# A change to a kernel

A Trainium2 kernel in Tile for eight cores. Each change is traced through the code before it is run; then its result is given, and at the end why.

## The inputs

From the reference program:

~~~python
kernel_name = 'mk_recurrent_d2_jaxref_r8_b607f4'
~~~

The reference program's inputs, by name, type and shape, before any split over the cores:

~~~text
L0_attn_x: bfloat16 [8, 512, 128]
L0_attn_w_qkv: bfloat16 [128, 384]
L0_attn_b_qkv: bfloat16 [384]
L0_attn_w_proj: bfloat16 [128, 128]
L0_attn_b_proj: bfloat16 [128]
L0_ffn_router_w: bfloat16 [128, 8]
L0_ffn_w1: bfloat16 [8, 128, 352]
L0_ffn_v1: bfloat16 [8, 128, 352]
L0_ffn_w2: bfloat16 [8, 352, 128]
L0_ffn_bias: bfloat16 [128]
L1_attn_Wq: bfloat16 [128, 128]
L1_attn_Wk: bfloat16 [128, 128]
L1_attn_Wv: bfloat16 [128, 128]
L1_attn_Wc: bfloat16 [128, 128]
L1_attn_Ltri: bfloat16 [16, 8, 8]
L1_ffn_Wr: bfloat16 [128, 8]
L1_ffn_br: bfloat16 [8]
L1_ffn_Wi: bfloat16 [8, 128, 512]
L1_ffn_bi: bfloat16 [8, 512]
L1_ffn_Wg: bfloat16 [8, 128, 512]
L1_ffn_bg: bfloat16 [8, 512]
L1_ffn_Wo: bfloat16 [8, 512, 128]
L1_ffn_bo: bfloat16 [8, 128]
L1_ffn_gamma: bfloat16 [8, 128]
L1_ffn_beta: bfloat16 [8, 128]
~~~

## The kernel

This version passes the check below. Parts that the changes do not touch are left out, as marked.

~~~python
import numpy as np
import concourse.tile as tile, concourse.bass as bass
from concourse import mybir
AF = mybir.ActivationFunctionType
ALU = mybir.AluOpType
AX = mybir.AxisListType
bf = mybir.dt.bfloat16
f16 = mybir.dt.float16
f32 = mybir.dt.float32
def input_shard_spec():
    return {"L0_attn_x": (("core_a", "core_b", "hbm"), None, None)}
def _consts():
    p = np.arange(128)
    ident = np.eye(128)
    blk = (p[:, None] // 8 == p[None, :] // 8) * 1.0
    low = blk * (p[None, :] % 8 <= p[:, None] % 8)
    r = p % 32
    nq = -1.0 * ((r >= 16) & (r < 24))
    nk = -1.0 * (((r >= 8) & (r < 16)) | (r == 24))
    causal = ((p[:, None] % 64) <= np.arange(64)[None, :]) * 1.0
    R = 2.0 * np.eye(128)
    R[:127, 127] = -2.0
    R[127] = 0.0
    one0 = np.zeros((128, 128))
    one0[0] = 1.0
    A = np.concatenate([ident, blk, low, np.diag(nq), np.diag(nk), causal, R, one0], 1)
    sel = np.stack([(r // 8 == i) * 1.0 for i in range(4)], 1)
    last = (p == 127) * 1.0
    B = np.concatenate([nq[:, None], nk[:, None], sel, 1.0 - last[:, None], last[:, None], (r == 24)[:, None] * 1.0], 1)
    return A.astype(np.float16), B.astype(np.float32)
PLAN = """
a.14:0 rt.0 rt.1 rt.2 a.2:1 rt.3 rt.5 rt.4 smm.5:0 rt.6 smm.0:1 rt.7 ga.2 rt.8 a.6:2 rt.9 vmax.0 ga.14 pv:0 ga.6 a.0:1 a.9:0 ga.0 vmax.5 a.10:2 smm.7:1
ga.9 a.17:1 ga.10 a.12:0 vmax.7 smm.6:0 ga.17 a.16:2 ga.12 pq.1.0:1 vmax.6 ga.16 wp.0.1 a.21:0 qh.1.0 a.20:2 rt.10 smm.3:1 ga.20 smm.4:0 rt.11 rt.12
QA.1.0 ga.21 a.1:2 wp.0.0 rt.13 vmax.4 a.13:0 ga.1 pq.1.1:1 ga.13 a.11:2 qh.1.1 vmax.3 a.8:0 smm.1:0 ga.11 wp.1.1 ga.8 a.4:2 vmax.1 smm.2:1 ga.4 fill:0
a.19:0 QA.1.1 a.18:2 ga.19 wp.2.1 rt.14 rt.15 smm.15:0 ga.18 rb vmax.2 rc:1 a.15:0 a.7:2 ga.15 rd VA ga.7 smm.9:1 wp.2.0 q2a.0:1 vmax.9 a.3:0 a.5:2
ga.3 ga.5 q2b.0 smm.14:1 vmax.15 tb0 st.0.1:0 st.0.11:1 rbp st.0.0:2 vmax.14 fill:3 fill:3 smm.10:0 exp.0.1 wp.1.0 exp.0.11 pq.2.0:0 vmax.10 exp.0.0
smm.8:1 st.0.2:1 st.0.3:2 qh.2.0 vmax.8 smm.11:0 exp.0.2 exp.0.3 fill:3 pq.2.1:1 QA.2.0 av.0.0:0 qh.2.1 xe.5 st.0.9:2 smm.12:1 vmax.11 st.0.8:0 exp.0.9
xe.2 exp.0.8 st.0.4:2 QA.2.1 smm.13:0 exp.0.4 st.0.5:0 vmax.13 st.0.10:1 wp.3.0 exp.0.5 fill:10 exp.0.10 st.0.7:2 fill:10 vmax.12 exp.0.7 fill:10
smm.16:0 st.0.15:0 st.0.14:1 st.0.6:2 exp.0.15 vmax.16 smm.21:1 wp.3.1 exp.0.6 q2a.1:0 exp.0.14 av.0.1 q2b.1 st.0.12:2 smm.20:0 vmax.21 st.0.13:1
st.1.2:0 av.0.2 exp.0.13 exp.1.2 vmax.20 st.1.3:1 fill:10 exp.0.12 xe.3 smm.18:1 st.1.10:0 exp.1.3 st.1.7:2 smm.17:0 exp.1.10 vmax.18 xe.1 st.1.6:1
av.0.3 exp.1.7 pq.3.0:0 avo_a.0 vmax.17 xe.0 exp.1.6 avo_b.0:2 qh.3.0 smm.19:1 st.1.15:1 avo_c.0 xe.4 smm.23:0 exp.1.15 QA.3.0 b.1:2 st.1.8:1 vmax.23
xe.6 bs.1 st.1.5:0 exp.1.8 pq.3.1:2 exp.1.5 vmax.19 h0.1 b.12:0 qh.3.1 b.0:1 QA.3.1 xe.7 st.1.1:0 smm.22:1 bs.0 vmax.22 exp.1.1 st.1.0:2 st.1.9:1 h0.0
exp.1.0 b.3:0 h0.12 exp.1.9 q2a.2:2 av.1.0:0 bs.3 smm.27:1 st.1.11:1 q2b.2 smm.31:0 h0.3 exp.1.11 st.1.4:0 vmax.27 st.2.8:2 exp.1.4 st.2.6:1 exp.2.6
av.1.1 vmax.31 st.2.2:0 smm.25:1 exp.2.8 st.2.0:1 av.1.2 exp.2.2 vmax.25 st.2.14:2 smm.24:0 exp.2.0 st.2.5:0 exp.2.14 b.2:1 vmax.24 exp.2.5 smm.30:1
st.2.12:2 bs.2 st.2.3:0 exp.2.12 vmax.30 b.5:1 h0.2 exp.2.3 b.4:2 st.1.12:0 smm.28:0 bs.4 smm.29:1 vmax.28 bs.5 st.2.7:2 h0.4 exp.1.12 st.1.13:1
exp.2.7 vmax.29 fill:11 h0.5 b.6:0 exp.1.13 st.2.4:2 bs.6 smm.26:0 st.2.10:1 b.18:1 exp.2.4 vmax.26 h0.6 exp.2.10 st.2.9:0 st.1.14:2 st.2.11:1 h0.18
b.20:0 exp.1.14 exp.2.11 av.1.3 h0.20 exp.2.9 q2a.3:2 st.2.1:1 avo_a.1 st.2.15:0 b.14:1 exp.2.1 q2b.3 exp.2.15 st.3.0:2 st.3.2:1 h0.14 av.2.0:0 exp.3.0
av.2.1 avo_b.1:0 exp.3.2 st.3.6:2 avo_c.1 st.3.5:1 exp.3.6 av.2.2 st.3.14:0 exp.3.5 st.3.15:2 b.16:0 exp.3.14 exp.3.15 st.3.7:1 st.3.8:0 h0.16 st.3.4:2
exp.3.8 b.10:1 exp.3.4 y.0:0 h0.10 exp.3.7 y.13 y.20 y.4 st.3.11:2 st.3.12:1 y.19 exp.3.12 y.10 exp.3.11 y.6 st.3.1:1 st.3.3:2 exp.3.1 y.11 y.3 exp.3.3
b.7:1 y.2 bs.7 st.2.13:2 y.12 exp.2.13 h0.7 st.3.9:1 y.5 exp.3.9 av.2.3 st.3.13:2 st.3.10:1 avo_a.2 y.14 exp.3.10 y.7 av.3.0:0 exp.3.13 av.3.1 tbl
av.3.2 av.3.3 b.9:1 b.8:2 bs.9 y.16 avo_a.3 h0.9 avo_b.2:1 y.21 bs.8 avo_c.2 y.15 y.17 avo_b.3:2 h0.8 y.9 avo_c.3 y.18 y.1 otr:1 y.8 otc yb th proj:2
gt sg x1
"""
def kernel(tc, ins, outs):
    nc = tc.nc
    V, S, G, P, SP = nc.vector, nc.scalar, nc.gpsimd, nc.tensor, nc.sync
    cn, cm = _consts()
    tcon = nc.inline_tensor(cn, name="tcon")
    tmask = nc.inline_tensor(cm, name="tmask")
    cscr = nc.dram_tensor("cscr", [8, 512], f16)
    MM = lambda out, lhsT, rhs, start=True, stop=True: P.matmul(out, lhsT=lhsT, rhs=rhs, start=start, stop=stop)
    AC = lambda out, lhsT, rhs, start, stop=True: P.matmul(out, lhsT=lhsT, rhs=rhs, start=start, stop=stop, skip_group_check=True)
    fl = lambda t: t.rearrange("p a b -> p (a b)")
    sb_cm = tc.sbuf_pool(name="sb", bufs=1)
    sb = sb_cm.__enter__()
    T = lambda shape, dt, name: sb.tile(shape, dt, name=name)
    sbw_cm = tc.sbuf_pool(name="sbw", bufs=2)
    sbw = sbw_cm.__enter__()
    x = T([128, 4, 128], bf, "x")
    SP.dma_start(out=x[:], in_=ins["L0_attn_x"].rearrange("b (p c) d -> p (b c) d", p=128))
    wqkv = T([128, 384], bf, "wqkv")
    S.dma_start(out=wqkv[:], in_=ins["L0_attn_w_qkv"][:, :])
    c16 = T([128, 960], f16, "c16")
    S.dma_start(out=c16[:], in_=tcon[:, :])
    ident, blk, low = c16[:, 0:128], c16[:, 128:256], c16[:, 256:384]
    dmask = (c16[:, 384:512], c16[:, 512:640])
    causal, R0, one0 = c16[:, 640:704], c16[:, 704:832], c16[:, 832:960]
    brow = T([128, 648], bf, "brow")
    V.memset(brow[:], 0.0)
    row = lambda k: ins[k].rearrange("(o f) -> o f", o=1)
    SP.dma_start(out=brow[0:1, 0:384], in_=row("L0_attn_b_qkv"))
    nmask = T([128, 9], f32, "nmask")
    S.dma_start(out=nmask[:], in_=tmask[:, :])
    rw = T([128, 16], bf, "rw")
    SP.dma_start(out=rw[:, 0:8], in_=ins["L0_ffn_router_w"][:, :])
    w1 = T([128, 2816], bf, "w1")
    v1 = T([128, 2816], bf, "v1")
    w2 = T([128, 22, 128], bf, "w2")
    SP.dma_start(out=w1[:].rearrange("d (e f) -> d e f", e=8), in_=ins["L0_ffn_w1"].rearrange("e d f -> d e f"))
    SP.dma_start(out=v1[:].rearrange("d (e f) -> d e f", e=8), in_=ins["L0_ffn_v1"].rearrange("e d f -> d e f"))
    SP.dma_start(out=brow[0:1, 384:512], in_=row("L0_attn_b_proj"))
    SP.dma_start(out=brow[0:1, 512:640], in_=row("L0_ffn_bias"))
    SP.dma_start(out=brow[0:1, 640:648], in_=row("L1_ffn_br"))
    SP.dma_start(out=w2[:], in_=ins["L0_ffn_w2"].rearrange("e f d -> (e f) d").rearrange("(j p) d -> p j d", p=128))
    wproj = T([128, 128], bf, "wproj")
    SP.dma_start(out=wproj[:], in_=ins["L0_attn_w_proj"][:, :])
    ET = mybir.EngineType
    ms = tc.manual_schedule(engines={ET.PE, ET.DVE, ET.Activation, ET.Pool})
    ms.__enter__()
    identb = T([128, 128], bf, "identb")
    wqp = T([128, 2, 4, 4, 32], bf, "wqp")
    nhalf = T([128, 8], f32, "nhalf")
    S.preload_act_table(AF.Gelu)
    ones = T([128, 512], bf, "ones")
    V.memset(ones[:], 1.0)
    G.memset(nhalf[:], -0.5)
    G.memset(wqp[:], 0.0)
    bqp = T([128, 4, 4, 32], bf, "bqp")
    V.memset(bqp[:], 0.0)
    wps_cm = tc.psum_pool(name="psw", bufs=1)
    wps = wps_cm.__enter__()
    warm_ps = wps.tile([128, 512], f32, name="warm")
    def warm(n):
        for _ in range(n):
            MM(warm_ps[:], ones[:, 0:128], ones[:])
    warm(14)
    def layernorm(src, name, gap=None):
        st = T([128, 4, 6], f32, name + "st")
        mv = T([128, 4, 2], f32, name + "mv")
        for c in range(4):
            V.bn_stats(st[:, c, :], src[:, c, :])
        for c in range(4):
            V.bn_aggr(mv[:, c, :], st[:, c, :])
        ve = T([128, 4], f32, name + "ve")
        V.tensor_scalar(ve[:], mv[:, :, 1], 1e-5, None, op0=ALU.add)
        rs = T([128, 4], f32, name + "rs")
        G.tensor_tensor(rs[:], ve[:], nhalf[:, 0:4], op=ALU.pow)
        if gap is not None:
            gap()
        return mv, rs
    def router_logits(pool_tile, xTh, xTl, rwap, brap):
        for c in range(4):
            sl = slice(128 * c, 128 * c + 128)
            MM(pool_tile[:, c, :], xTh[:, sl], rwap, True, False)
            if brap is not None:
                MM(pool_tile[:, c, :], one0, brap, False, False)
            MM(pool_tile[:, c, :], xTl[:, sl], rwap, False, True)
    B8 = lambda a: a[:].unsqueeze(2).to_broadcast([128, 4, 8])
    BIG = [128, 4, 8]
    def top2(lg_ps, name):
        lg = T(BIG, f32, name + "lg")
        V.tensor_copy(lg[:], lg_ps[:])
        m1 = T([128, 4], f32, name + "m1")
        V.tensor_reduce(m1[:], lg[:], axis=AX.X, op=ALU.max)
        ls = T(BIG, f32, name + "ls")
        V.tensor_tensor(ls[:], lg[:], B8(m1), op=ALU.subtract)
        eq = T(BIG, f32, name + "eq")
        V.tensor_scalar(eq[:], ls[:], 0.0, None, op0=ALU.is_ge)
        l2 = T(BIG, f32, name + "l2")
        V.scalar_tensor_tensor(l2[:], eq[:], -1e30, ls[:], op0=ALU.mult, op1=ALU.add)
        m2 = T([128, 4], f32, name + "m2")
        V.tensor_reduce(m2[:], l2[:], axis=AX.X, op=ALU.max)
        mk = T(BIG, f32, name + "mk")
        V.tensor_tensor(mk[:], ls[:], B8(m2), op=ALU.is_ge)
        return ls, eq, mk, m2
    l0_cm = tc.sbuf_pool(name="l0", bufs=1)
    l0 = l0_cm.__enter__()
    T0 = lambda shape, dt, name: l0.tile(shape, dt, name=name)
    xT0 = T0([128, 512], f16, "xT0")
    xL0 = T0([128, 512], f16, "xL0")
    QA = T0([128, 4, 512], bf, "QA")
    KA = T0([128, 4, 512], bf, "KA")
    VA = T0([128, 4, 16, 32], f16, "VA")
    cb = T0([128, 8, 512], f16, "cb")
    xe = T0([128, 8, 512], f16, "xe")
    ga = T0([128, 22, 512], f16, "ga")
    h0 = T0([128, 22, 512], f16, "h0")
    mpad = T0([128, 4, 4, 128], bf, "mpad")
    Oa = T0([128, 4, 16, 8], f16, "Oa")
    G.memset(mpad[:, 0], 0.0)
    x1 = T([128, 4, 128], f32, "x1")
    mv0, rs0 = layernorm(x, "a", lambda: [V.tensor_copy(wqp[:, k, :, :, 8 * r : 8 * r + 8], wqkv[:, 128 * k : 128 * k + 128].rearrange("p (g i d) -> p g i d", g=4, i=4)) for k in range(2) for r in range(3)])
    for r in range(3):
        G.tensor_copy(bqp[0:1, :, :, 8 * r : 8 * r + 8], brow[0:1, 0:128].rearrange("p (g i d) -> p g i d", g=4, i=4))
    xn0 = T([128, 4, 128], f32, "xn0")
    xh0 = T([128, 4, 128], f16, "xh0")
    xl0 = T([128, 4, 128], f16, "xl0")
    for c in range(4):
        V.tensor_scalar(xn0[:, c, :], x[:, c, :], mv0[:, c, 0:1], rs0[:, c : c + 1], op0=ALU.subtract, op1=ALU.mult)
        if c % 2 == 1:
            V.tensor_copy(xh0[:, c - 1 : c + 1, :], xn0[:, c - 1 : c + 1, :])
    V.tensor_tensor(xl0[:], xn0[:], xh0[:], op=ALU.subtract)
    G.tensor_copy(identb[:], ident)
    G.memset(mpad[:, 1:4], 0.0)
    G.memset(VA[:], 0.0)
    zer = T0([128, 128], f16, "zer")
    G.memset(zer[:], 0.0)
    G.memset(VA[:, :, :, 8:9], 1.0 / 64)
    warm(4)
    wps_cm.__exit__(None, None, None)
    with tc.psum_pool(name="ps0", bufs=1) as ps:
        SB = [ps.tile([128, 2, 512], f32, name="sb%d" % i) for i in range(2)]
        XB = [ps.tile([128, 512], f32, name="xb%d" % i) for i in range(4)]
        v4 = lambda t: t.rearrange("p (a b) -> p a b", a=4)
        as16 = lambda t, dt: v4(t[:].bitcast(dt)[:, 0:512])
        def transpose4(dst, src, eng, idn, dt, bank):
            t = as16(bank, dt)
            for c in range(4):
                P.transpose(t[:, c, :], src[:, c, :], idn)
            (S.copy if eng is S else V.tensor_copy)(dst, bank[:].bitcast(dt)[:, 0:512])
        def qk_mm(pq, g, k, part):
            wv = wqp[:, k, g].rearrange("p i d -> p (i d)")
            if part == 0:
                AC(pq[:], wv, xT0[:], True, False)
                if k == 0:
                    AC(pq[:], bqp[:, g].rearrange("p i d -> p (i d)"), ones[:], False, False)
            else:
                AC(pq[:], wv, xL0[:], False, True)
        Hbuf = [T0([128, 512], bf, "H%d" % i) for i in range(8)]
        def qk_h(pq, g, k):
            H = Hbuf[2 * g + k]
            if k:
                S.activation(H[:], pq[:], AF.Identity, bias=nmask[:, 8:9])
            else:
                S.copy(H[:], pq[:])
            return H
        def qk_v(pq, H, g, k):
            V.scalar_tensor_tensor((QA, KA)[k][:, g, :], H[:], nmask[:, k : k + 1], pq[:], op0=ALU.mult, op1=ALU.add)
        def qk_s(pq, H, g, k):
            AC(pq[:], dmask[k], H[:], False, True)
            S.copy((QA, KA)[k][:, g, :], pq[:])
        def warm2(n, b=3):
            for _ in range(n):
                MM(XB[b][:], ones[:, 0:128], ones[:])
# ... lines 225 to 243 left out
        def op(eng, name, dur, key, fn, deps=(), bank=None, free=(), reads=(), mode="F", cap=None, cons=None, lag=0):
            ops.append(dict(eng=eng, name=name, dur=dur, key=key, fn=fn, deps=list(deps), bank=bank, free=list(free), reads=list(reads), mode=mode, cap=cap, cons=cons, lag=lag))
        home = {}
        bank = lambda owner: (XB if home[owner][0] == "X" else SB)[home[owner][1]]
        NB = lambda g, t: (g, t % 4, t // 4)
        def smm(s):
            g, qc, ip = NB(s // 8, s % 8)
            sp = bank(("s", s))
            for u in range(2):
                i = 2 * ip + u
                MM(sp[:, u, :], QA[32 * i : 32 * i + 32, g, 128 * qc : 128 * qc + 128], KA[32 * i : 32 * i + 32, g, :])
        def vmax(s):
            g, qc, ip = NB(s // 8, s % 8)
            V.tensor_reduce(mpad[:, g, qc, :].rearrange("p (i r) -> p i r", i=4)[:, 2 * ip : 2 * ip + 2, 24], bank(("s", s))[:], axis=AX.X, op=ALU.max)
        for s in range(32):
            g = s // 8
            op("PE", ("smm", s), 263, s - 2.5, lambda s=s: smm(s), deps=[("QA", g, 0), ("QA", g, 1)] if g else [], bank=("S", ("s", s)), mode="R")
            op("DVE", ("vmax", s), 1131, s, lambda s=s: vmax(s), deps=[("smm", s)], free=[("s", s)], reads=[("s", s)])
        Hs = {}
        for g in range(1, 4):
            for k in range(2):
                kk = 8 * g - 6.5 + 1.5 * k
                def f1(g=g, k=k):
                    qk_mm(bank(("pq", g, k)), g, k, 0)
                    qk_mm(bank(("pq", g, k)), g, k, 1)
                def f2(g=g, k=k):
                    Hs[g, k] = qk_h(bank(("pq", g, k)), g, k)
                op("PE", ("pq", g, k), 526 if k else 789, kk, f1, bank=("X", ("pq", g, k)))
                op("ACT", ("qh", g, k), 478, kk - 2, f2, deps=[("pq", g, k)])
                op("DVE", ("QA", g, k), 663, kk + 1, lambda g=g, k=k: qk_v(bank(("pq", g, k)), Hs[g, k], g, k), deps=[("qh", g, k)], free=[("pq", g, k)])
        Q2s = {}
        Es = {}
        Ebuf = [T0([128, 512], bf, "E%d" % i) for i in range(20)]
        def q2a(g):
            mt = as16(bank(("mt", g)), bf)
            for qc in range(4):
                P.transpose(mt[:, qc, :], mpad[:, g, qc, :], identb[:])
        def q2b(g):
            Q2 = T0([128, 512], bf, "Q2_%d" % g)
            V.tensor_tensor(Q2[:], QA[:, g, :], bank(("mt", g))[:].bitcast(bf)[:, 0:512], op=ALU.add)
            Q2s[g] = Q2
        def st_mm(g, n):
            kc, i = n // 4, n % 4
            MM(bank(("st", g, n))[:], KA[32 * i : 32 * i + 32, g, 128 * kc : 128 * kc + 128], Q2s[g][32 * i : 32 * i + 32, :])
        def st_exp(g, n):
            E = Ebuf[(16 * g + n) % 20]
            S.activation(E[:], bank(("st", g, n))[:], AF.Exp, scale=float(8 ** -0.5))
            Es[g, n] = E
        def av(g, kc):
            for i in range(4):
                AC(bank(("av", g))[32 * i : 32 * i + 32, :], VA[:, kc, 4 * g + i, :], Es.pop((g, 4 * kc + i))[:], kc == 0, kc == 3)
        O16s = {}
        def avo_a(g):
            O16s[g] = sbw.tile([128, 512], f16, name="O16")
            S.copy(O16s[g][:], bank(("av", g))[:])
        def avo_b(g):
            tp = as16(bank(("tpo", g)), f16)
            for qc in range(4):
                P.transpose(tp[:, qc, :], O16s[g][:, 128 * qc : 128 * qc + 128], ident)
        def avo_c(g):
            tp = bank(("tpo", g))[:].bitcast(f16)[:, 0:512].rearrange("p (c i r) -> p c i r", c=4, i=4)
            rd = sbw.tile([128, 4, 4, 1], f32, name="rd")
            V.reciprocal(rd[:], tp[:, :, :, 8:9])
            V.tensor_tensor(Oa[:, :, 4 * g : 4 * g + 4, :], tp[:, :, :, 0:8], rd[:].to_broadcast([128, 4, 4, 8]), op=ALU.mult)
        for g in range(4):
            b0 = 8 * (g + 1)
            op("PE", ("q2a", g), 264, b0 - 3, lambda g=g: q2a(g), deps=[("vmax", s) for s in range(8 * g, 8 * g + 8)], bank=("X", ("mt", g)))
            op("DVE", ("q2b", g), 335, b0 - 3, lambda g=g: q2b(g), deps=[("q2a", g)], free=[("mt", g)])
            for n in range(16):
                op("PE", ("st", g, n), 263, b0 + n / 2, lambda g=g, n=n: st_mm(g, n), deps=[("q2b", g)], bank=("X", ("st", g, n)), mode="R", cons="A")
                d = [("st", g, n), ("tb0",)]
                if 16 * g + n >= 20:
                    pn = 16 * g + n - 20
                    d.append(("av", pn // 16, (pn % 16) // 4))
                op("ACT", ("exp", g, n), 478, b0 + n / 2, lambda g=g, n=n: st_exp(g, n), deps=d, free=[("st", g, n)], reads=[("st", g, n)])
            for kc in range(4):
                op("PE", ("av", g, kc), 263, b0 + 2 * kc + 3, lambda g=g, kc=kc: av(g, kc), deps=[("exp", g, 4 * kc + i) for i in range(4)] + [("VA",)] + ([("av", g, kc - 1)] if kc else []), bank=("M", ("av", g)) if kc == 0 else None, mode="C")
            op("ACT", ("avo_a", g), 478, b0 + 8, lambda g=g: avo_a(g), deps=[("av", g, 3)], free=[("av", g)])
            op("PE", ("avo_b", g), 264, b0 + 10, lambda g=g: avo_b(g), deps=[("avo_a", g)], bank=("X", ("tpo", g)))
            op("DVE", ("avo_c", g), 420, b0 + 10, lambda g=g: avo_c(g), deps=[("avo_b", g)], free=[("tpo", g)])
        rt = {}
        def R_(name, shape=None):
            rt[name] = T0(shape or BIG, f32, "r0" + name)
            return rt[name][:]
        g_ = lambda n: rt[n][:]
        r4 = [128, 4]
        b8 = lambda n: B8(rt[n])
        rops = [
            lambda: V.tensor_copy(R_("lg"), lgp),
# ... lines 333 to 344 left out
            lambda: V.tensor_reduce(R_("den", r4), g_("pe"), axis=AX.X, op=ALU.add),
            lambda: V.tensor_tensor(R_("pq"), g_("pm"), g_("rn"), op=ALU.mult),
            lambda: V.reciprocal(R_("rd", r4), g_("den")),
        ]
        for n, f in enumerate(rops):
            if n == 4:
                op("ACT", ("rt", n), 230, -5, f, deps=[("rt", 2)])
            else:
                op("DVE", ("rt", n), 269 if n == 10 else 130, -1 + n / 3, f, deps=[("rt", 4 if n == 8 else (3 if n == 5 else n - 1))] if n else [], free=[("lgp",)] if n == 0 else [])
        def route_b():
            rt["cwh"] = cwh = T0([128, 8, 4], f16, "cwh")
            V.tensor_tensor(cwh[:].rearrange("p e c -> p c e"), g_("pq"), b8("rd"), op=ALU.mult)
        ctp = lambda: bank(("ctp",))[0:32, :].bitcast(f16)[:, 0:128]
        def route_c():
            P.transpose(ctp(), rt["cwh"][:].rearrange("p e c -> p (e c)"), ident)
        def route_d():
            cts = T0([32, 128], f16, "cts")
            V.tensor_copy(cts[:], ctp())
            SP.dma_start(out=cscr[:, :].rearrange("e (c t) -> (e c) t", c=4), in_=cts[:])
            SP.dma_start(out=cb[:], in_=cscr[:, :].rearrange("(o e) t -> o e t", o=1).to_broadcast([128, 8, 512]))
            wload(3)
            SP.dma_start(out=wo[:], in_=ins["L1_ffn_Wo"].rearrange("e f d -> (e f) d").rearrange("(j p) d -> p j d", p=128))
        op("DVE", ("rb",), 130, 4.5, route_b, deps=[("rt", 15)])
        op("PE", ("rc",), 66, 0, route_c, deps=[("rb",)], bank=("X", ("ctp",)))
        op("DVE", ("rd",), 131, 0, route_d, deps=[("rc",)], free=[("ctp",)])
        for e in range(8):
            op("Pool", ("xe", e), 1107, 5 + e / 4, lambda e=e: G.tensor_tensor(xe[:, e, :], xT0[:], cb[:, e, :], op=ALU.mult), deps=[("rd",)], lag=7000)
        def vproj():
            pv = v4(bank(("pv",))[:])
            for c in range(4):
                MM(pv[:, c, :], xT0[:, 128 * c : 128 * c + 128], wqkv[:, 256:384], True, False)
                MM(pv[:, c, :], one0, brow[:, 256:384], False, True)
        def vproj_c():
            V.tensor_scalar(VA[:, :, :, 0:8], v4(bank(("pv",))[:]).rearrange("p c (h d) -> p c h d", h=16), 1.0 / 64, None, op0=ALU.mult)
        op("PE", ("pv",), 528, 7, vproj, bank=("M", ("pv",)))
        op("DVE", ("VA",), 598, 7.5, vproj_c, deps=[("pv",)], free=[("pv",)])
        def b_mm(b, j):
            f0 = 128 * j
            while f0 < 128 * j + 128:
                e = f0 // 352
                o = f0 - 128 * j
                n = min(352 * e + 352, 128 * j + 128) - f0
                if o == 32 and n > 32:
                    n = 32
                MM(b[o : o + n, :], v1[:, f0 : f0 + n], xe[:, e, :])
                f0 += n
        def b_info(j):
            es = sorted({f // 352 for f in range(128 * j, 128 * j + 128)})
            return es, 263 * (1 if len(es) == 1 else 3 if (352 * es[1] - 128 * j) == 32 else 2)
        for j in range(22):
            op("PE", ("a", j), 263, -1 + j * 0.4, lambda j=j: MM(bank(("a", j))[:], w1[:, 128 * j : 128 * j + 128], xT0[:]), bank=("X", ("a", j)), cap=3, cons="A")
            op("ACT", ("ga", j), 478, -2 + j * 0.4, lambda j=j: S.activation(ga[:, j, :], bank(("a", j))[:], AF.Gelu), deps=[("a", j)], free=[("a", j)], reads=[("a", j)])
        op("ACT", ("tb0",), 1283, 6, lambda: S.preload_act_table(AF.Exp), deps=[("ga", j) for j in range(22)])
        NA = 10
        bss = {}
        bsb = [T0([128, 512], f16, "bs%d" % i) for i in range(3)]
        for j in range(NA):
            es, dur = b_info(j)
            kk = 17 + 2.4 * j
            def f2(j=j):
                bss[j] = bsb[j % 3]
                S.copy(bss[j][:], bank(("b", j))[:])
            op("PE", ("b", j), dur, kk, lambda j=j: b_mm(bank(("b", j)), j), deps=[("xe", e) for e in es], bank=("X", ("b", j)), cap=2, cons="A")
            op("ACT", ("bs", j), 478, kk, f2, deps=[("b", j)] + ([("h0", j - 3)] if j > 2 else []), free=[("b", j)], reads=[("b", j)])
            op("Pool", ("h0", j), 1107, kk, lambda j=j: G.tensor_tensor(h0[:, j, :], ga[:, j, :], bss[j][:], op=ALU.mult), deps=[("bs", j), ("ga", j)])
        for j in range(NA, 22, 2):
            i0, i1 = b_info(j), b_info(j + 1)
            def f1(j=j):
                for u in range(2):
                    b_mm(bank(("b", j))[:, u, :], j + u)
            op("PE", ("b", j), i0[1] + i1[1], 32 + (j - NA) / 2, f1, deps=[("xe", e) for e in set(i0[0] + i1[0])], bank=("S", ("b", j)))
            op("DVE", ("h0", j), 1131, 33 + (j - NA) / 2, lambda j=j: V.tensor_tensor(h0[:, j : j + 2, :], ga[:, j : j + 2, :], bank(("b", j))[:], op=ALU.mult), deps=[("b", j), ("ga", j), ("ga", j + 1)], free=[("b", j)])
        def yacc(j):
            py = v4(bank(("py",))[:])
            for c in range(4):
                AC(py[:, c, :], h0[:, j, 128 * c : 128 * c + 128], w2[:, j, :], j == 0 and c == 0, False)
        for j in range(22):
            op("PE", ("y", j), 264, 34 + j / 2, lambda j=j: yacc(j), deps=[("h0", j if j < NA else j - (j - NA) % 2)] + ([("y", 0)] if j else []), bank=None if j else ("X", ("py",)))
        def later_loads():
            w4 = T([128, 4, 128], bf, "w4")
            for i, k in enumerate(["Wq", "Wk", "Wv", "Wc"]):
                SP.dma_start(out=w4[:, i, :], in_=ins["L1_attn_" + k][:, :])
            ltri = T([128, 8], bf, "ltri")
            SP.dma_start(out=ltri[:], in_=ins["L1_attn_Ltri"].rearrange("h e j -> (h e) j"))
            SP.dma_start(out=rw[:, 8:16], in_=ins["L1_ffn_Wr"][:, :])
            gb = T([8, 2, 128], bf, "gb")
            SP.dma_start(out=gb[:, 0, :], in_=ins["L1_ffn_gamma"][:, :])
            SP.dma_start(out=gb[:, 1, :], in_=ins["L1_ffn_beta"][:, :])
            gam = T([128, 8, 128], bf, "gam")
            SP.dma_start(out=gam[:], in_=ins["L1_ffn_gamma"].rearrange("(o e) d -> o e d", o=1).to_broadcast([128, 8, 128]))
            wo = T([128, 32, 128], bf, "wo")
            bo2 = T([1, 8, 128], bf, "bo2")
            SP.dma_start(out=bo2[:], in_=ins["L1_ffn_bo"].rearrange("(o e) d -> o e d", o=1))
            return w4, ltri, gb, gam, wo, bo2
        w4, ltri, gb, gam, wo, bo2 = later_loads()
        wP = [T([128, 8, 512], f16, "wP%d" % k) for k in range(2)]
        Rb = T([128, 8, 128], f16, "Rb")
        bo3 = T([1, 8, 128], f16, "bo3")
        wbc = [T0([128, 8, 512], bf, "wbc%d" % k) for k in range(2)]
        def wload(q):
            for k in range(2):
                e2 = slice(2 * q, 2 * q + 2)
                w = ins[("L1_ffn_Wi", "L1_ffn_Wg")[k]]
                SP.dma_start(out=wP[k][:].bitcast(bf)[:, e2, :], in_=w[e2].rearrange("e d f -> d e f"))
                SP.dma_start(out=wbc[k][:, e2, :], in_=w[e2, 127:128].rearrange("e o f -> o e f").to_broadcast([128, 2, 512]))
        for q in range(3):
            wload(q)
        def wprep(k, q):
            e2 = slice(2 * q, 2 * q + 2)
            G.tensor_tensor(wP[k][0:127, e2, :], wP[k][:].bitcast(bf)[0:127, e2, :], wbc[k][0:127, e2, :], op=ALU.subtract)
            if q == 3:
                G.dma_start(out=wP[k][127:128], in_=ins[("L1_ffn_bi", "L1_ffn_bg")[k]].rearrange("(o e) f -> o e f", o=1))
        def rbprep():
            G.tensor_copy(Rb[0:127], R0[0:127].unsqueeze(1).to_broadcast([127, 8, 128]))
            G.tensor_scalar(bo3[:], bo2[:], 2.0, None, op0=ALU.mult)
            SP.dma_start(out=Rb[127:128], in_=bo3[:])
        for q in range(4):
            for k in range(2):
                op("Pool", ("wp", q, k), 2071 + 500 * (q == 3), 28 + 3 * q + k, lambda k=k, q=q: wprep(k, q), deps=[("rd",) if q == 3 else ("rt", 0)], lag=(4500, 7500, 10500, 9000)[q])
        op("Pool", ("rbp",), 1300, 60, rbprep, deps=[("rt", 15)])
        th = T0([128, 512], f32, "th")
        gt = T0([128, 512], f32, "gt")
        OT = T0([128, 512], f16, "OT")
        sg = gt
        def ybias():
            py = v4(bank(("py",))[:])
            for c in range(4):
                AC(py[:, c, :], one0, brow[:, 512:640], False, c == 3)
        def proj():
            psj = v4(bank(("psj",))[:])
            for c in range(4):
                MM(psj[:, c, :], OT[:, 128 * c : 128 * c + 128], wproj[:], True, False)
                MM(psj[:, c, :], one0, brow[:, 384:512], False, True)
        def otr():
            t = as16(bank(("otp",)), f16)
            for c in range(4):
                P.transpose(t[:, c, :], Oa[:, c].rearrange("p h d -> p (h d)"), ident)
        op("PE", ("yb",), 264, 60, ybias, deps=[("y", j) for j in range(22)])
        op("ACT", ("tbl",), 1283, 60, lambda: S.preload_act_table(AF.Gelu), deps=[("exp", 3, n) for n in range(16)])
        op("ACT", ("th",), 478, 60, lambda: S.activation(th[:], bank(("py",))[:], AF.Tanh, scale=0.5), deps=[("yb",), ("tbl",)])
        op("DVE", ("gt",), 598, 60, lambda: V.scalar_tensor_tensor(gt[:], th[:], 1.0, bank(("py",))[:], op0=ALU.add, op1=ALU.mult), deps=[("th",)])
        op("PE", ("otr",), 264, 60, otr, deps=[("avo_c", g) for g in range(4)], bank=("X", ("otp",)))
        op("ACT", ("otc",), 478, 60, lambda: S.copy(OT[:], bank(("otp",))[:].bitcast(f16)[:, 0:512]), deps=[("otr",)], free=[("otp",)])
        op("PE", ("proj",), 528, 60, proj, deps=[("otc",)], bank=("X", ("psj",)))
        op("DVE", ("sg",), 598, 60, lambda: V.scalar_tensor_tensor(sg[:], gt[:], 0.5, bank(("psj",))[:], op0=ALU.mult, op1=ALU.mult), deps=[("proj",), ("gt",)])
        op("DVE", ("x1",), 598, 60, lambda: V.tensor_tensor(fl(x1[:]), sg[:], fl(x[:]), op=ALU.add), deps=[("sg",)])
        home[("lgp",)] = ("X", 2)
        byname = {".".join(map(str, o["name"])): o for o in ops}
        for tok in PLAN.split():
            name, _, bk = tok.partition(":")
            if name == "fill":
                if int(bk) < 10:
                    MM(XB[int(bk)][:], ones[:, 0:128], ones[:])
                else:
                    AC(XB[3][:], zer[:], ones[:], False, False)
                continue
            o = byname.pop(name)
            if o["bank"]:
                kind, owner = o["bank"]
                home[owner] = ("S", int(bk)) if kind == "S" else ("X", 3 if kind == "M" else int(bk))
            o["fn"]()
        assert not byname
    l0_cm.__exit__(None, None, None)
    l1_cm = tc.sbuf_pool(name="l1", bufs=1, reuse_waits="tile")
    l1 = l1_cm.__enter__()
    sbx_cm = tc.sbuf_pool(name="sbx", bufs=2, reuse_waits="tile")
    sbx = sbx_cm.__enter__()
    T1 = lambda shape, dt, name: l1.tile(shape, dt, name=name)
    mv1, rs1 = layernorm(x1, "b")
    xh1 = T1([128, 4, 128], f16, "xh1")
    for c in range(4):
        V.tensor_scalar(xh1[:, c, :], x1[:, c, :], mv1[:, c, 0:1], rs1[:, c : c + 1], op0=ALU.subtract, op1=ALU.mult)
    xn1 = T1([128, 4, 128], f32, "xn1")
    xl1 = T1([128, 4, 128], f16, "xl1")
    xTm = T1([128, 512], f16, "xTm")
    xT1 = T1([128, 512], f16, "xT1")
    xL1 = T1([128, 512], f16, "xL1")
    with tc.psum_pool(name="ps1", bufs=1) as ps:
        Mt = lambda shape, dt, name: ps.tile(shape, dt, name=name, tag="f", bufs=2)
        Rt = lambda shape, dt, name: ps.tile(shape, dt, name=name, tag="r", bufs=2)
        Et = lambda shape, dt, name: ps.tile(shape, dt, name=name, tag="e", bufs=2)
        def tr(dst, src, eng):
            t = Mt([128, 4, 128], f16, "tp")
            for c in range(4):
                P.transpose(t[:, c, :], src[:, c, :], ident)
            (S.copy if eng is S else V.tensor_copy)(dst, fl(t[:]))
        def warm5(n):
            w = Rt([128, 512], f32, "warm5")
            for _ in range(n):
                MM(w[:], ones[:, 0:128], ones[:])
        warm5(12)
        t = Mt([128, 4, 128], f16, "tp")
        for c in range(4):
            P.transpose(t[:, c, :], xh1[:, c, :], ident)
        V.tensor_scalar(xTm[:], fl(t[:]), nmask[:, 6:7], nmask[:, 7:8], op0=ALU.mult, op1=ALU.add)
        S.copy(xT1[:], fl(t[:]))
        warm5(3)
        for c in range(4):
            G.tensor_scalar(xn1[:, c, :], x1[:, c, :], mv1[:, c, 0:1], rs1[:, c : c + 1], op0=ALU.subtract, op1=ALU.mult)
        G.tensor_tensor(xl1[:], xn1[:], xh1[:], op=ALU.subtract)
        rg = T1([128, 8, 4, 128], f16, "rg")
        est = T1([128, 8, 4, 6], f32, "est")
        aa = T1([128, 8, 4], f32, "aa")
        am = T1([128, 4, 2, 8], f16, "am")
        dg = T1([128, 8, 4, 128], f16, "dg")
        cw = T1(BIG, f32, "cw")
        G.memset(am[:, :, 0, 6:8], 0.0)
# ... lines 552 to 554 left out
        def r_chunk(e, c, prev):
            if c == 0:
                rs_[e] = Rt([128, 4, 128], f32, "r")
            r = rs_[e]
            sl = slice(128 * c, 128 * c + 128)
            MM(r[:, c, :], xTm[:, sl], Rb[:, e, :], True, False)
            for q, (t, u) in enumerate(prev):
                MM(r[:, c, :], t[:, u, sl], wo[:, 4 * e + q, :], False, q == 3)
        def r_fin(e):
            r = rs_.pop(e)
            for c in range(4):
                V.bn_stats(est[:, e, c, :], r[:, c, :])
            V.tensor_tensor(rg[:, e], r[:], gam[:, e, :].unsqueeze(1).to_broadcast([128, 4, 128]), op=ALU.mult)
        def r_last(e):
            r = rs_.pop(e)
            for c in range(4):
                V.bn_stats(est[:, e, c, :], r[:, c, :])
            sm, rs = expert_stats_a(e, 1)
            mn = sbx.tile([128, 4], f32, name="mn")
            V.tensor_scalar(mn[:], sm[:], 0.5, None, op0=ALU.mult)
            for c in range(4):
                V.scalar_tensor_tensor(rg[:, e, c, :], r[:, c, :], mn[:, c : c + 1], gam[:, e, :], op0=ALU.subtract, op1=ALU.mult)
            return lambda: expert_stats_b(e, 1, sm, rs)
        def expert_step(e, p1, p2, cur, pieces):
            for idx in range(4):
                jp, k = idx // 2, idx % 2
                if e < 8:
# ... lines 582 to 584 left out
                    if k == 0:
                        g1 = sbx.tile([128, 2, 512], f16, name="ga1", bufs=3)
                        S.activation(g1[:], a[:], AF.Gelu)
                    else:
                        t1 = sbx.tile([128, 2, 512], f16, name="tb1", bufs=3)
# ... lines 590 to 600 left out
                if e < 8 and k == 1:
                    tp = sbx.tile([128, 2, 512], f16, name="tp1", bufs=2)
                    V.tensor_scalar(tp[:], t1[:], 1.0, None, op0=ALU.add)
                    hh = sbx.tile([128, 2, 512], f16, name="hh", bufs=6)
# ... lines 605 to 608 left out
        def expert_stats_a(e0, n):
            st = est[:, e0 : e0 + n].rearrange("p e c s -> p (e c) s")
            tl = lambda nm: sbx.tile([128, 4 * n], f32, name=nm + str(n))
            sm, df, vv, ve, rs = tl("sm"), tl("df"), tl("vv"), tl("ve"), tl("rs")
            V.tensor_tensor(df[:], st[:, :, 1], st[:, :, 4], op=ALU.subtract)
            V.tensor_tensor(vv[:], st[:, :, 2], st[:, :, 5], op=ALU.add)
            V.tensor_tensor(df[:], df[:], df[:], op=ALU.mult)
            V.scalar_tensor_tensor(ve[:], df[:], 32.0, vv[:], op0=ALU.mult, op1=ALU.add)
            V.tensor_scalar(ve[:], ve[:], 1.0 / 128, 4e-12, op0=ALU.mult, op1=ALU.add)
            G.tensor_tensor(rs[:], ve[:], nhalf[:, 0 : 4 * n], op=ALU.pow)
            V.tensor_tensor(sm[:], st[:, :, 1], st[:, :, 4], op=ALU.add)
            return sm, rs
        def expert_stats(e0, n):
            sm, rs = expert_stats_a(e0, n)
            return lambda: expert_stats_b(e0, n, sm, rs)
        def expert_stats_b(e0, n, sm, rs):
            av_ = aa[:, e0 : e0 + n, :]
            V.tensor_tensor(av_, rs[:].rearrange("p (e c) -> p e c", e=n), cw[:, :, e0 : e0 + n].rearrange("p c e -> p e c"), op=ALU.mult)
            idb = ident.unsqueeze(1).to_broadcast([128, 4 * n, 128])
            D = lambda eng, out, sc: eng.tensor_tensor(out.rearrange("p e c t -> p (e c) t"), idb, sc.rearrange("p e c -> p (e c)").unsqueeze(2).to_broadcast([128, 4 * n, 128]), op=ALU.mult)
            if n == 2:
                V.scalar_tensor_tensor(am[:, :, 0, e0 : e0 + n].rearrange("p c e -> p e c"), sm[:].rearrange("p (e c) -> p e c", e=n), -0.5, av_, op0=ALU.mult, op1=ALU.mult)
                D(G, dg[:, e0 : e0 + n], av_)
            else:
                D(V, dg[:, e0 : e0 + 1], av_)
        w4T = T1([128, 4, 128], bf, "w4T")
        LT = T1([128, 128], bf, "LT")
# ... lines 636 to 643 left out
        KV = T1([128, 4, 2, 128], bf, "KV")
        St = T1([128, 8, 128], bf, "St")
        Am = T1([128, 4, 4, 4, 64], bf, "Am")
        Y = T1([128, 4, 128], bf, "Y")
        YT = T1([128, 512], bf, "YT")
        s1 = T1([128, 512], f32, "s1")
        def la_prep():
            pw = Mt([128, 4, 128], bf, "pw")
            for i in range(4):
                P.transpose(pw[:, i, :], w4[:, i, :], identb[:])
            S.copy(w4T[:], pw[:])
        def la_prep1():
            plt = Mt([128, 128], bf, "plt")
            P.transpose(plt[:], Lbd[:].rearrange("p h j -> p (h j)"), identb[:])
            V.tensor_copy(LT[:], plt[:])
        def la_prep2():
            pB = Mt([128, 128], f32, "pB")
            MM(pB[:], LT[:], LT[:])
            V.tensor_copy(Bm[:], pB[:])
        def la_prep3():
            pM = Mt([128, 128], f32, "pM")
            MM(pM[:], Bm[:], w4T[:, 3, :])
            V.tensor_copy(Mw[:], pM[:])
        def la0q():
            pq = Mt([128, 512], f32, "pq1")
            MM(pq[:], w4T[:, 0, :], xTo[:])
            S.copy(Qp[:], pq[:])
        def la0k():
            pk = Mt([128, 512], f32, "pk1")
            MM(pk[:], w4T[:, 1, :], xTo[:])
            Kp = T1([128, 512], bf, "Kp")
            S.copy(Kp[:], pk[:])
            for i in range(4):
                V.tensor_scalar(K4[:, i, :], Kp[:], nmask[:, 2 + i : 3 + i], None, op0=ALU.mult)
        def la1(c2):
            pk = Mt([128, 2, 2, 128], f32, "pkv")
            for u in range(2):
                c = 2 * c2 + u
                MM(pk[:, u, :, :], xTo[:, 128 * c : 128 * c + 128], w4T[:, 1:3, :])
            S.copy(KV[:, 2 * c2 : 2 * c2 + 2], pk[:])
# ... lines 684 to 697 left out
        def la3(r, ip):
            pa = Mt([128, 2, 4, 64], f32, "pa")
            R = 32 * r
            for i in range(2):
                for c in range(4):
                    for s_ in range(2):
                        sl = slice(128 * c + 64 * s_, 128 * c + 64 * s_ + 64)
                        MM(pa[64 * s_ : 64 * s_ + 64, i, c, :], K4[R : R + 32, 2 * ip + i, sl], Qp[R : R + 32, sl])
            pas = sbx.tile([128, 2, 4, 64], bf, name="pas", bufs=3)
            if ip == 0:
                S.copy(pas[:], pa[:])
            (V if ip else G).tensor_tensor(Am[:, r, 2 * ip : 2 * ip + 2].rearrange("p i c l -> p (i c) l"), (pa if ip else pas)[:].rearrange("p i c l -> p (i c) l"), causal.unsqueeze(1).to_broadcast([128, 8, 64]), op=ALU.mult)
        yh = {}
        def la4(c):
            if c == 0:
                yh[0] = Mt([128, 4, 128], f32, "pY")
            pY = yh[0]
            for s_ in range(2):
                AC(pY[64 * s_ : 64 * s_ + 64, c, :], Qp[:, 128 * c + 64 * s_ : 128 * c + 64 * s_ + 64], St[:, 2 * c + s_, :], c == 0, False)
            for h in range(16):
                for s_ in range(2):
                    hs = slice(8 * h, 8 * h + 8)
                    AC(pY[64 * s_ : 64 * s_ + 64, c, hs], Am[64 * s_ : 64 * s_ + 64, h // 4, h % 4, c, :], KV[64 * s_ : 64 * s_ + 64, c, 1, hs], False, True)
            if c == 3:
                S.copy(Y[:], pY[:])
        def la5():
            pYT = Mt([128, 4, 128], bf, "pYT")
            for c in range(4):
                P.transpose(pYT[:, c, :], Y[:, c, :], identb[:])
            S.copy(YT[:], fl(pYT[:]))
        def la6():
            ps1 = Mt([128, 4, 128], f32, "ps1")
            for c in range(4):
                MM(ps1[:, c, :], YT[:].rearrange("p (q c) -> p c q", c=4)[:, c, :], Mw[:])
            S.mul(s1[:], fl(ps1[:]), 0.5)
# ... lines 733 to 746 left out
        def am_tr():
            pt = Mt([8, 4, 2, 128], f16, "pt")
            for c in range(4):
                for k in range(2):
                    P.transpose(pt[:, c, k, :], am[:, c, k, :], ident)
            S.copy(amT[:], pt[:])
        L = lambda f, *a: (lambda: f(*a))
# ... lines 754 to 757 left out
        after = {1: L(expert_stats, 0, 2), 3: L(expert_stats, 2, 2), 5: L(expert_stats, 4, 2)}
# ... lines 759 to 790 left out
        for hf in range(2):
            sl = slice(256 * hf, 256 * hf + 256)
            V.tensor_tensor(g1_[:, sl], s1[:, sl], fl(pfs[hf][:]), op=ALU.mult)
            V.scalar_tensor_tensor(sg1[:, sl], th1[:, sl], 1.0, g1_[:, sl], op0=ALU.add, op1=ALU.mult)
            V.tensor_tensor(xo[:, hf, :], sg1[:, sl], fl(x1[:])[:, sl], op=ALU.add)
    ms.__exit__(None, None, None)
    every = [T1([128, 8, 256], bf, "every%d" % hf) for hf in range(2)]
    ov = outs[0].rearrange("r (p c) d -> p r (c d)", p=128)
# ... lines 799 to 803 left out
    for hf in range(2):
        (SP, S)[hf].dma_start(out=ov[:, :, 256 * hf : 256 * hf + 256], in_=every[hf][:])
    sbx_cm.__exit__(None, None, None)
    l1_cm.__exit__(None, None, None)
# ... lines 808 to 810 left out
~~~

## The check

Each version is built for the chip and then run in the instruction-level simulator with its race detector on. The run must end, and the outputs must be finite and agree with the reference within bounds. A version can fail by a data race, a semaphore race, a deadlock, NaN or inf, wrong values, a read of memory that it has not written, or a refusal by the build. The simulator fills memory that was never written with NaN and refuses most reads of bytes that still belong to an earlier tile. Tile gives a tile its slot at its first write; tiles of one tag take their slots in the order in which the code first writes them, while other ready work may be reordered; a deadlock over slots is found when the kernel is built. The race detector takes semaphore waits and drains, with what follows from them, as order. Queue order serves between TensorE's matmuls and transposes, except in the row-tile case below; on another engine it does not order a compute instruction's write after an earlier compute instruction's read, whatever the distance. It also counts as data races, when nothing orders them, two engines on one PSUM bank and 32-partition quadrant, reads included; two matmuls from different row tiles of one tiling mode into one bank and quadrant; and two Pool instructions in which different Q7 cores both read or both write the same 16 partitions, the cores being counted from each operand's start partition. A wait on an engine's compute instruction covers its earlier compute instructions. Most reads of SBUF or PSUM bytes last written under another tensor's name are refused, padding included.

## Change 1, to the kernel above

~~~diff
--- before.py
+++ after.py
@@ -95,7 +95,7 @@
     wproj = T([128, 128], bf, "wproj")
     SP.dma_start(out=wproj[:], in_=ins["L0_attn_w_proj"][:, :])
     ET = mybir.EngineType
-    ms = tc.manual_schedule(engines={ET.PE, ET.DVE, ET.Activation, ET.Pool})
+    ms = tc.manual_schedule(engines={ET.PE, ET.DVE, ET.Activation, ET.Pool, ET.SP})
     ms.__enter__()
     identb = T([128, 128], bf, "identb")
     wqp = T([128, 2, 4, 4, 32], bf, "wqp")
@@ -433,13 +433,13 @@
             gam = T([128, 8, 128], bf, "gam")
             SP.dma_start(out=gam[:], in_=ins["L1_ffn_gamma"].rearrange("(o e) d -> o e d", o=1).to_broadcast([128, 8, 128]))
             wo = T([128, 32, 128], bf, "wo")
-            bo2 = T([1, 8, 128], bf, "bo2")
-            SP.dma_start(out=bo2[:], in_=ins["L1_ffn_bo"].rearrange("(o e) d -> o e d", o=1))
+            bo2 = T([8, 128], bf, "bo2")
+            SP.dma_start(out=bo2[:], in_=ins["L1_ffn_bo"][:, :])
             return w4, ltri, gb, gam, wo, bo2
         w4, ltri, gb, gam, wo, bo2 = later_loads()
         wP = [T([128, 8, 512], f16, "wP%d" % k) for k in range(2)]
         Rb = T([128, 8, 128], f16, "Rb")
-        bo3 = T([1, 8, 128], f16, "bo3")
+        bo3 = T([8, 128], f16, "bo3")
         wbc = [T0([128, 8, 512], bf, "wbc%d" % k) for k in range(2)]
         def wload(q):
             for k in range(2):
@@ -457,11 +457,11 @@
         def rbprep():
             G.tensor_copy(Rb[0:127], R0[0:127].unsqueeze(1).to_broadcast([127, 8, 128]))
             G.tensor_scalar(bo3[:], bo2[:], 2.0, None, op0=ALU.mult)
-            SP.dma_start(out=Rb[127:128], in_=bo3[:])
+            SP.dma_start(out=Rb[127:128].rearrange("o e d -> (o e) d"), in_=bo3[:])
         for q in range(4):
             for k in range(2):
                 op("Pool", ("wp", q, k), 2071 + 500 * (q == 3), 28 + 3 * q + k, lambda k=k, q=q: wprep(k, q), deps=[("rd",) if q == 3 else ("rt", 0)], lag=(4500, 7500, 10500, 9000)[q])
-        op("Pool", ("rbp",), 1300, 60, rbprep, deps=[("rt", 15)])
+        op("Pool", ("rbp",), 1200, 60, rbprep, deps=[("rt", 15)])
         th = T0([128, 512], f32, "th")
         gt = T0([128, 512], f32, "gt")
         OT = T0([128, 512], f16, "OT")
~~~

### Trace

1. The diff, hunk by hunk.
 - `ET.SP` joins the engine set of `tc.manual_schedule`, so SP's DMAs inside the region keep code order.
 - `bo2` goes from `[1, 8, 128]` to `[8, 128]` bf16, and its load becomes `ins["L1_ffn_bo"][:, :]`.
 - `bo3` goes from `[1, 8, 128]` to `[8, 128]` f16.
 - The last DMA of `rbprep` writes `Rb[127:128].rearrange("o e d -> (o e) d")`.
 - The duration given for `rbp` goes from 1300 to 1200.
 - No PSUM bank, tag or hand-written semaphore is touched.

2. SP order: can SP now wait on something behind itself? Inside the region the printed SP DMAs are, in code order:
 - `later_loads` (w4, ltri, rw, gb, gam, bo2);
 - `wload(0)`, `wload(1)` and `wload(2)`, two DMAs per k;
 - in `route_d`, the `cscr` store, the `cb` load, `wload(3)` and `wo`;
 - in `rbprep`, the row into `Rb`.

 The first group and the first three wloads write fresh bufs=1 tiles and read only inputs. The `cscr` store waits for `V.tensor_copy(cts[:], ctp())`, which precedes it in the code and traces back through `rc`, `rb` and `rt.15`. None of these needs a later SP DMA. The `cb` load waits for the store's completion. `wload(3)` and `wo` have no producers. The `Rb` row waits for Pool's `bo3`. Every wait points backwards in one code order that PE, DVE, Activation and Pool also keep, so no cycle arises.

3. Consumers of the delayed loads. In PLAN, `rd` comes before `VA`; all `wp.3.*` and `xe.*` come later. `wprep(k, 3)` on Pool reads `wP[:, 6:8]` and `wbc[:, 6:8]`, whose DMAs stand in code at `rd`. Pool may stall, but SP does not need Pool until `rbp`. At `rbp`, Pool's prior work is `wp.0.0`, `wp.2.0`, several others and the `xe.5`-independent part; `xe.5` follows `rbp`. Pool reaches `bo3` without needing the `Rb` DMA. The SP lines that may sit in the omitted layer-1 code are not visible.

4. DRAM round trip through `cscr`: does fixed order lose the wait? The Trainium skill's DMA page says that two DMAs on one queue are not ordered and that the completion semaphore is needed. Tile tracks the write-then-read on `cscr` and emits that wait whatever the engine set; the set governs ordering of instructions, not dependency tracking. A Pool DMA, `G.dma_start(out=wP[k][127:128], ...)`, already lives inside the region on a listed engine.

5. New shapes of `bo2` and `bo3`. The old source pattern `"(o e) d -> o e d"` with o=1 shows that `L1_ffn_bo` is 2-D, and bo2 gives 8 x 128 = 1024 elements: source `[8, 128]`, destination `[8, 128]`, both bf16, hence no cast on SP. `G.tensor_scalar(bo3[:], bo2[:], 2.0, ...)` covers partitions 0 to 7, SBUF to SBUF, all in Q7 core 0. Both tiles shrink from 2048 to 256 bytes per partition, so space falls. The bytes are fully written before being read: bo2 by its DMA, bo3 by Pool.

6. The destination view. `Rb` is `[128, 8, 128]` f16, with 1024 elements per row. `Rb[127:128]` has steps 1024, 128, 1 and counts 1, 8, 128. Merging o and e asks for 1024 = 8 x 128, which holds, so the view is `[[128, 8], [1, 128]]` at flat offset 127 x 1024 = 130048. First trip e=0: 130048 to 130175. Middle e=4: 130560 to 130687. Last e=7: 130944 to 131071, the tensor's last element. In flat terms all eight pieces lie in partition 127, exactly where the old `[1, 8, 128]` view put them, with `bo3` partition e going to expert e.

7. Could dim 0 instead be taken as partitions 127 to 134? The Trainium skill's SBUF page says that a compute engine's dim 0 must step exactly one row; this operand is a DMA's. The DMA page says that the DGE takes the partition from dim 0 and warns about later dims that step partitions. Here no later dim does, but dim 0 steps 128 elements, not a row. The Trainium skill does not say how a dim-0 step below a row is treated. Read by its address step of 256 bytes it is right; read as a partition index it would run out of bounds or be refused. This remains open as the main risk.

8. Overlap on `Rb`: Pool's copy writes `Rb[0:127]`, the DMA only row 127. The reader `MM(r[:, c, :], xTm[:, sl], Rb[:, e, :], True, False)` comes later in code and has a tracked dependency on both writers. Same tile name, no gap in coverage: 127 rows plus one.

9. Weighing. Order, space, coverage and dtypes close. The duration is a number kept in `ops` and PLAN is fixed, so it changes no instruction. The riskiest new access is the merged view of row 127; the arithmetic 127 x 1024 + 128e + d reaches the intended bytes and matches the source shape. The likeliest failure would be a refusal of that view by the build. The forecast is a pass, with real doubt there.

Verdict before the run: it passes the check (chance of passing: 57 in 100).

### Result

The version was refused by the build.

~~~text
ValueError: I-487: neuron-cc cannot compile the DMA traced at kernel.py:548. Its destination access pattern on Rb_313 is [[128, 8], [1, 128]] ([step, count] in elements, after Bass reshaped it to match the other side), starting at element 130048. Dim 0 has a step of 128, but dim 0 on SB visits partitions, which are 1024 elements apart in this tensor. To stay inside one partition, make that partition dim 0 with a count of 1 and put the steps in later dims, for example tile[p : p + 1, :].rearrange("o (a b) -> o a b", b=...). To visit several partitions, step a multiple of 1024 elements, or issue one DMA for each step of dim 0.
~~~

## Trying a fix

Step 7 raised this fault and left it open. I-487 refuses the destination [[128, 8], [1, 128]] on `Rb` at 130048: dim 0 visits partitions, which are 1024 elements apart. The rearranged `out=` line set it off; a repair must pair each `bo3` partition with its own piece of row 127.

~~~diff
--- before.py
+++ after.py
@@ -458,5 +458,6 @@
             G.tensor_copy(Rb[0:127], R0[0:127].unsqueeze(1).to_broadcast([127, 8, 128]))
             G.tensor_scalar(bo3[:], bo2[:], 2.0, None, op0=ALU.mult)
-            SP.dma_start(out=Rb[127:128].rearrange("o e d -> (o e) d"), in_=bo3[:])
+            for e in range(8):
+                SP.dma_start(out=Rb[127:128, e, :], in_=bo3[e : e + 1, :])
         for q in range(4):
             for k in range(2):
~~~

Each transfer now has one partition and 128 contiguous elements on both sides, so dim 0 has count 1 and nothing needs reshaping. The eight pieces are disjoint and fill row 127. Seven more DMAs lengthen SP's ordered queue, but every wait still points backwards. The left-out layer-1 lines and the SP ordering, not yet run, carry the remaining doubt; a pass is likely. Chance of passing: 85 in 100.

The patched version passed the check.

The run confirms that the build accepts eight one-partition transfers and that the whole version, SP ordering included, then passes; the patched version was not run on a chip. The patch cures the fault for the check and keeps the eight-partition `bo2` and `bo3` and `ET.SP`. It gives up the single DMA into row 127, which becomes eight DMAs of 256 bytes.

## Why change 1 failed

Dim 0 of the SBUF side of a DMA visits partitions, so a dim 0 with a count above 1 must step whole rows of the tensor. The rule is the message's, and the Trainium skill's DMA page supports it: the DGE takes the partition from dim 0 only. Before the change both sides were one partition wide, and `out=Rb[127:128]` kept the expert and element steps in later dims.

On a chip. The build refuses this version, so no program exists and nothing reaches a chip.

The trace in hindsight. Step 7 asked the right question and left it open, although it had noted that the DGE takes the partition from dim 0. With that, a dim 0 of count 8 means eight partitions, and 128 is not a multiple of 1024; the printed shape of `Rb` and the rearrange string were enough to conclude.

Step 6 had prepared this: in flat terms, it said, "all eight pieces lie in partition 127", and it took that to mean that the new view goes exactly where the old one went. The offsets 130048 to 131071 are counted correctly, but flat indexing is not how dim 0 is read. Step 8's "the DMA only row 127" rests on the same flat reading. Step 9 then let that arithmetic carry the verdict, although it named the merged view as the place a refusal would come.

Step 3 speaks of "the `xe.5`-independent part", which describes nothing in the code; `PLAN` simply puts `xe.5` after `rbp`. Step 2 calls every tile of the first group fresh, but `rw` is not: its columns 0 to 7 were loaded before the region. The load inside the region writes columns 8 to 15 and needs no later SP DMA, so the step's conclusion stands. The refusal says nothing against the SP ordering of steps 2 to 4, and the patched version, which keeps `ET.SP`, passes.

To carry over. When a change rearranges the SBUF side of a DMA, write out the pattern's dim 0. If its count is above 1, its step must be a whole number of the tensor's rows; flat offsets that land in the right row do not make it legal.
